# A change to a kernel

A Trainium2 kernel in raw Bass. Each change is traced through the code before it is run; then its result is given, and at the end why.

## The inputs

From the reference program:

~~~python
kernel_name = 'mk_seq_postln_d1_jaxref_r4_98ecc4'
~~~

The reference program's inputs, by name, type and shape:

~~~text
L0_attn_hidden: float32 [8, 512, 512]
L0_attn_time_decay: float32 [512]
L0_attn_time_first: float32 [512]
L0_attn_time_mix_key: float32 [1, 1, 512]
L0_attn_time_mix_value: float32 [1, 1, 512]
L0_attn_time_mix_receptance: float32 [1, 1, 512]
L0_attn_Wk: float32 [512, 512]
L0_attn_Wv: float32 [512, 512]
L0_attn_Wr: float32 [512, 512]
L0_attn_Wo: float32 [512, 512]
L0_ffn_router_w: float32 [8, 512]
L0_ffn_down_w: float32 [8, 16, 512]
L0_ffn_up_w: float32 [8, 512, 16]
~~~

## The kernel

This version passes the check below. Parts that the changes do not touch are left out, as marked.

~~~python
import math
from contextlib import ExitStack
import concourse.bass as bass
from concourse import mybir
F32 = mybir.dt.float32
F32R = mybir.dt.float32r
ALU = mybir.AluOpType
ACT = mybir.ActivationFunctionType
AX = mybir.AxisListType
NB, T, H = 8, 512, 512
C = H // 128
NT = T // 128
E, I = 8, 16
EI = E * I
HD = EI + E
U = NB * C
LAST = NB - 1
NEG = -1e38
EPS = 1e-5
NKT = 4
NRW = 8
CLIP = 22.0
E_CLIP = math.exp(-CLIP)
TABLES = "natural_log_exp_and_others"
def rwkv_moe_postln(nc, x, xt, vec, wk, wv, wr, wo, dr, up, tri, out):
    with ExitStack() as ctx:
        def sb(name, shape, dt=F32):
            return ctx.enter_context(nc.sbuf_tensor(name, shape, dt))
        def bank(name):
            return ctx.enter_context(nc.psum_tensor(name, [128, 512], F32))
        def sem(name):
            return ctx.enter_context(nc.semaphore(name))
        WKH, WKL = sb("WKH", [128, C, H], F32R), sb("WKL", [128, C, H], F32R)
        WVH, WVL = sb("WVH", [128, C, H], F32R), sb("WVL", [128, C, H], F32R)
        WRH, WRL = sb("WRH", [128, C, H], F32R), sb("WRL", [128, C, H], F32R)
        WO = sb("WO", [128, C, H])
        DR = sb("DR", [128, C, HD])
        UP = sb("UP", [128, H])
        IDN = sb("IDN", [128, 128])
        TRI = sb("TRI", [128, E * E])
        VEC = sb("VEC", [128, 5, C])
        CST = sb("CST", [128, 4, C])
        XT = sb("XT", [128, C, T + 1])
        XN = [sb(f"XN{i}", [128, NT, H]) for i in range(2)]
        D = sb("D", [128, C, T])
        KT = [sb(f"KT{i}", [128, T]) for i in range(NKT)]
        KH, KL = sb("KH", [128, C, T], F32R), sb("KL", [128, C, T], F32R)
        VH, VL = sb("VH", [128, C, T], F32R), sb("VL", [128, C, T], F32R)
        RH, RL = sb("RH", [128, C, T], F32R), sb("RL", [128, C, T], F32R)
        M = sb("M", [128, T + 1])
        EX = [sb(f"EX{i}", [128, 2, T]) for i in range(2)]
        NUM, DEN = sb("NUM", [128, T + 1]), sb("DEN", [128, T + 1])
        NU, DQ = sb("NU", [128, T]), sb("DQ", [128, T])
        SCR = sb("SCR", [128, C, T])
        RW = [sb(f"RW{i}", [128, T]) for i in range(NRW)]
        X1T = sb("X1T", [128, C, T])
        HS = [sb(f"HS{i}", [128, NT, HD]) for i in range(2)]
        AGT = sb("AGT", [128, T])
        GS = sb("GS", [128, 3, NT * E])
        GM = sb("GM", [128, 3, NT])
        SUM1, SQ1, LV1, RS1, NM1 = (sb(n + "1", [128, 3 * NT]) for n in ("SUM", "SQ", "LV", "RS", "NM"))
        SUM2, SQ2, LV2, RS2, NM2 = (sb(n + "2", [128, 3 * NT]) for n in ("SUM", "SQ", "LV", "RS", "NM"))
        PK = [bank("PK0"), bank("PK1")]
        PV, PR = bank("PV"), bank("PR")
        PP, PH, PT, PU = bank("PP"), bank("PH"), bank("PT"), bank("PU")
        TD, NTD, CC, QB = (CST[:, i, :] for i in range(4))
        JUNK = SCR[:, 3, :]
        def full(b, which, c):
            if which == 2:
                return D[:, c, :]
            if b == 0:
                return RW[1 + c][:, :] if which else SCR[:, c, :]
            return KT[(C * (2 * b + which) + c) % NKT][:, :]
        def xn_at(t):
            b, n = divmod(t, NT)
            return XT[:, n, 1:T + 1] if b == LAST else XN[b % 2][:, n, :]
        def col(t):
            b, n = divmod(t, NT)
            i = NT * (2 if b == LAST else b % 2) + n
            return slice(i, i + 1)
        STEPS = [(b, 0, NT) for b in range(LAST)] + [(LAST, 0, NT // 2), (LAST, NT // 2, NT)]
# ... lines 82 to 103 left out
        PARTS = [Part(k) for k in range(len(STEPS))]
        def tail_bank(t, *banks):
            return banks[t % NT][:, :]
        def projected_at(t):
            return tail_bank(t, PP, PT, PK[0], PH) if t // NT == LAST else PP[:, :]
        def turned_at(t):
            return tail_bank(t, PK[1], PV, PK[1], PV) if t // NT == LAST else PT[:, :]
        def x1t_at(t):
            b, n = divmod(t, NT)
            if b == LAST:
                return D[:, :, 128 * n:128 * n + 128]
            return X1T[:, 2 + t % 2, :].rearrange("p (c t) -> p c t", c=C)
# ... lines 116 to 119 left out
        def hs_at(t):
            p = PARTS[step_of(t)]
            return p.hs[:, t - p.tiles[0], :]
        def sems(names):
            return {n: sem("s_" + n) for n in names.split()}
        q = sems("vec ws0 ws1 ws2 wo dr up tri out0 out1 out2 out3 xt0 xt1 xt2 xt3 xn0 xn1 xn2 xn3 xm0 xm1 xm2 xm3 "
                 "cm idn etd td cc hw lw z0 "
                 "d kt hi lo k v r kc vc rc m w rl eb ea eq den p num bb c e rr t g ln f rw "
                 "wo_ res sq1 lv1 rs1 nm1 nrp tr x1t h hc gx gm gd gr gs gw gt ge gq ga gk gg "
                 "sa se sl sg sh agd agt agc up_ res2 sq2 lv2 rs2 nm2 nrm2")
        block = ctx.enter_context(nc.Block())
        SLOTS = range(U)
        def tiles_of(s):
            if s < C:
                return []
            if s < C * LAST:
                return [s - C]
            return list(range(NT * (LAST - 1), NT * LAST))[2 * (s - C * LAST):2 * (s - C * LAST) + 2]
        def batch(b):
            return 0 <= b < NB
        def gated(s):
# ... lines 141 to 144 left out
        def _(eng):
            def load_xt(b, c):
                if b:
                    eng.wait_ge(q["kt"], 3 * C * (b - 1) + 2 * C + c + 1)
                eng.dma_start(XT[:, c, 1:T + 1], xt[b, 128 * c:128 * c + 128, :]).then_inc(q[f"xt{c}"], 16)
            def load_xn(b, n):
                if b == LAST:
                    eng.wait_ge(q["kt"], 3 * C * NB)
                    eng.dma_start(XT[:, n, 1:T + 1], x[b, 128 * n:128 * n + 128, :]).then_inc(q[f"xt{n}"], 16)
                    return
                if b >= 2:
                    eng.wait_ge(q[f"out{n}"], 16 * (b - 1))
                eng.dma_start(XN[b % 2][:, n, :], x[b, 128 * n:128 * n + 128, :])\
                   .then_inc(q[f"x{'nm'[b % 2]}{n}"], 16)
            def store(b, n):
                eng.wait_ge(q["nrm2"], NT * b + n + 1)
                eng.dma_start(out[b, 128 * n:128 * n + 128, :], xn_at(NT * b + n)).then_inc(q[f"out{n}"], 16)
            def load_w(dst, src, s):
                eng.dma_start(dst[:, :, :], src.rearrange("(c p) n -> p c n", p=128)).then_inc(q[s], 16)
            eng.dma_start(VEC[:, :, :], vec).then_inc(q["vec"], 16)
            for c in range(C):
                load_xt(0, c)
            load_w(X1T, wk, "ws0")
            load_w(XN[0], wv, "ws1")
            load_w(XN[1], wr, "ws2")
            load_w(WO, wo, "wo")
            load_w(DR, dr, "dr")
            eng.dma_start(UP[:, :], up).then_inc(q["up"], 16)
            eng.dma_start(TRI[:, :], tri).then_inc(q["tri"], 16)
            for c in range(C):
                load_xt(1, c)
            for i in range(2):
                eng.wait_ge(q["lw"], i + 2)
                eng.wait_ge(q["vr"[i]], 1 + i)
                for n in range(NT):
                    load_xn(i, n)
            for c in range(C):
                load_xt(2, c)
            for b in range(1, LAST):
                for n in range(2 if b >= 2 else 0):
                    store(b - 2, n)
                for n in range(2 if b >= 2 else 0):
                    load_xn(b, n)
                for c in range(C):
                    if b + 2 <= LAST:
                        load_xt(b + 2, c)
                    elif b == LAST - 1:
                        load_xn(LAST, c)
                for n in range(2, NT if b >= 2 else 0):
                    store(b - 2, n)
                for n in range(2, NT if b >= 2 else 0):
                    load_xn(b, n)
            for b in range(LAST - 2, NB):
                for n in range(NT):
                    store(b, n)
            for n in range(NT):
                eng.wait_ge(q[f"out{n}"], 16 * NB)
        @block.tensor
        def _(eng):
            def whole(dst, stage, u, which):
                o = slice(128 * u, 128 * u + 128)
                eng.wait_ge(q[f"ws{which}"], 16)
                for c in range(C):
                    eng.wait_ge(q["kt"], C * which + c + 1)
                    last = eng.matmul(dst[:, :], stage[:, c, o], full(0, which, c), start=(c == 0), stop=(c == C - 1))
                return last
            def split(dst, weights, high, low, u, which, freed):
                b, j = divmod(u, C)
                o = slice(128 * j, 128 * j + 128)
                wh, wl = weights
                first = j == 0 if b else u == 1 + which // 2
                if first and b == 0:
                    eng.wait_ge(q["hw"], which + 1)
                    eng.wait_ge(q["lw"], which + 1)
                for c in range(C):
                    if first:
                        eng.wait_ge(q["hi"], C * (3 * b + which) + c + 1)
                    eng.matmul(dst[:, :], wh[:, c, o], high[:, c, :], start=(c == 0), stop=False)
                    eng.matmul(dst[:, :], wl[:, c, o], high[:, c, :], start=False, stop=False)
                    if first:
                        eng.wait_ge(q["lo"], C * (3 * b + which) + c + 1)
                    last = eng.matmul(dst[:, :], wh[:, c, o], low[:, c, :], start=False, stop=(c == C - 1))
                    if j == C - 1 and c < C - 1:
                        last.then_inc(q[freed], 1)
                return last
            def key(u):
                if u >= 2:
                    eng.wait_ge(q["num"], u - 1)
                last = split(PK[u % 2], (WKH, WKL), KH, KL, u, 0, "kc") if u else whole(PK[0], X1T, u, 0)
                last.then_inc(q["k"], 1)
            def value(u):
                eng.wait_ge(q["c"], u)
                last = split(PV, (WVH, WVL), VH, VL, u, 1, "vc") if u else whole(PV, XN[0], u, 1)
                last.then_inc(q["v"], 1)
            def rec(u):
                eng.wait_ge(q["rw"], u)
                last = split(PR, (WRH, WRL), RH, RL, u, 2, "rc") if u > 1 else whole(PR, XN[1], u, 2)
                last.then_inc(q["r"], 1)
            def projected(t, chunks):
                b, n = divmod(t, NT)
                for c in chunks:
                    last = eng.matmul(projected_at(t), RW[(C * b + c) % NRW][:, 128 * n:128 * n + 128], WO[:, c, :],
                                      start=(c == 0), stop=(c == C - 1))
                return last
            def project(t):
                b, n = divmod(t, NT)
                if n == 0:
                    eng.wait_ge(q["rw"], C * (b + 1))
                if t == 0:
                    eng.wait_ge(q["wo"], 16)
                else:
                    eng.wait_ge(q["res"], t)
                projected(t, range(C)).then_inc(q["wo_"], 1)
# ... lines 258 to 272 left out
            def turn(t):
                b, n = divmod(t, NT)
                if t == 0:
                    eng.wait_ge(q["idn"], 1)
                elif b < LAST:
                    eng.wait_ge(q["x1t"], t)
# ... lines 279 to 285 left out
                for c in range(C):
                    last = eng.transpose(turned_at(t)[:, 128 * c:128 * c + 128],
                                         xn_at(t)[:, 128 * c:128 * c + 128], IDN[:, :])
                last.then_inc(q["tr"], 1)
            def hidden(t):
                b, n = divmod(t, NT)
                if t == 0:
                    eng.wait_ge(q["dr"], 16)
                if b == LAST and n == 0:
                    eng.wait_ge(q["rw"], U)
# ... lines 296 to 302 left out
                for c in range(C):
                    last = eng.matmul(hidden_at(t), x1t_at(t)[:, c, :], DR[:, c, :],
                                      start=(c == 0), stop=(c == C - 1))
                last.then_inc(q["h"], 1)
            def ffn_turn(k):
                p = PARTS[k]
                eng.wait_ge(q["agd"], k + 1)
                if p.b == LAST:
                    eng.wait_ge(q["res"], NT * LAST + 3 + k - LAST)
                else:
                    eng.wait_ge(q["res2"], NT * k)
                for n in range(p.n):
                    o = slice(128 * n, 128 * n + 128)
                    last = eng.transpose(p.turned_at[:, o], p.s2[:, o], IDN[:, :])
                last.then_inc(q["agt"], 1)
            def ffn_up(t):
                b, n = divmod(t, NT)
                k = step_of(t)
                o = 128 * (t - PARTS[k].tiles[0])
                if t == 0:
                    eng.wait_ge(q["up"], 16)
                eng.wait_ge(q["agc"], k + 1)
                if b == LAST and n == 0:
                    eng.wait_ge(q["res"], t + 2)
                elif b == LAST and n >= 2:
                    eng.wait_ge(q["x1t"], t + 1)
                else:
                    eng.wait_ge(q["res2"], t)
                eng.matmul(up_at(t), PARTS[k].agt[:, o:o + 128], UP[:, :],
                           start=True, stop=True).then_inc(q["up_"], 1)
            eng.wait_ge(q["z0"], 1)
            for _ in range(5):
                eng.matmul(PP[:, :], RW[0][:, 0:128], RW[0][:, :], start=True, stop=True)
            key(0)
            value(0)
            for s in SLOTS:
                b, j = divmod(s, C)
                t2, t3 = NT * (b - 2), NT * (b - 3)
                now, past = tiles_of(s), tiles_of(s - 1)
                if s == 0:
                    rec(0)
                if s < U - 1:
                    key(s + 1)
                if j == 3 and batch(b - 2):
                    ffn_up(t2 + 1)
                if j == 0 and batch(b - 3):
                    ffn_up(t3 + 3)
                if j == 0:
                    for t in now[:1]:
                        project(t)
                if s:
                    rec(s)
                if j == 2 and batch(b - 2):
                    ffn_turn(b - 2)
                for t in past[:1]:
# ... lines 358 to 405 left out
        def _(eng):
            eng.preload_act_table_set(TABLES)
            def act(s, *a, **k):
                eng.activation(*a, **k).then_inc(q[s], 1)
            def decay_gates(u):
                j, w, ex = u % C, PK[u % 2], EX[u % 2]
                eng.wait_ge(q["w"], u + 1)
                if u >= 2:
                    eng.wait_ge(q["num"], u - 1)
                    eng.wait_ge(q["bb"], u - 1)
                    eng.wait_ge(q["e"], u - 1)
                if u == 0:
                    eng.wait_ge(q["cc"], 2)
                act("rl", ex[:, 0, :], w[:, :], ACT.Relu, scale=-1.0)
                act("rl", ex[:, 1, :], w[:, :], ACT.Relu, bias=QB[:, j:j + 1], scale=-1.0)
                act("rl", w[:, :], w[:, :], ACT.Relu)
            def decay_exps(u):
                w, ex = PK[u % 2], EX[u % 2]
                eng.wait_ge(q["rl"], 3 * u + 1)
                act("eb", ex[:, 0, :], ex[:, 0, :], ACT.Exp, scale=-1.0)
                eng.wait_ge(q["rl"], 3 * u + 3)
                act("ea", w[:, :], w[:, :], ACT.Exp, scale=-1.0)
                act("eq", ex[:, 1, :], ex[:, 1, :], ACT.Exp, bias=CLIP, scale=-1.0)
            def receptance(u):
                eng.wait_ge(q["r"], u + 1)
                act("rr", PR[:, :], PR[:, :], ACT.Relu, bias=CLIP)
                eng.wait_ge(q["rr"], u + 1)
                act("t", PR[:, :], PR[:, :], ACT.Exp, scale=-1.0)
            def log_g(u):
                eng.wait_ge(q["g"], u + 1)
                act("ln", PR[:, :], PR[:, :], ACT.Ln, scale=math.exp(CLIP))
            def factor(u):
                eng.wait_ge(q["ln"], u + 1)
                act("f", PR[:, :], PR[:, :], ACT.Exp, scale=-1.0)
            def highs(b, which, chunks=range(C)):
                high, done, freed = ((KH, "k", "kc"), (VH, "v", "vc"), (RH, "r", "rc"))[which]
                for c in chunks:
                    i = C * (3 * b + which) + c
                    eng.wait_ge(q["kt"], i + 1)
                    if b and c < C - 1:
                        eng.wait_ge(q[freed], (C - 1) * (b - 1) + c + 1)
                    elif b:
                        eng.wait_ge(q[done], C * b)
                    act("hi", high[:, c, :], full(b, which, c), ACT.Copy)
            def spread(t):
                eng.wait_ge(q["res"], t + 1)
                act("sq1", JUNK, xn_at(t), ACT.Square, bias=SUM1[:, col(t)], scale=-float(H),
                    accum_out=SQ1[:, col(t)])
                eng.wait_ge(q["sq1"], t + 1)
                act("lv1", LV1[:, col(t)], SQ1[:, col(t)], ACT.Ln, bias=EPS, scale=float(H) ** -3)
                eng.wait_ge(q["lv1"], t + 1)
                act("rs1", RS1[:, col(t)], LV1[:, col(t)], ACT.Exp, scale=-0.5)
            def spread2(t):
                eng.wait_ge(q["res2"], t + 1)
                act("sq2", JUNK, xn_at(t), ACT.Square, bias=SUM2[:, col(t)], scale=-float(H),
                    accum_out=SQ2[:, col(t)])
                eng.wait_ge(q["sq2"], t + 1)
                act("lv2", LV2[:, col(t)], SQ2[:, col(t)], ACT.Ln, bias=EPS, scale=float(H) ** -3)
                eng.wait_ge(q["lv2"], t + 1)
                act("rs2", RS2[:, col(t)], LV2[:, col(t)], ACT.Exp, scale=-0.5)
            def turned(t):
                eng.wait_ge(q["tr"], t + 1)
                if t == NT * LAST:
                    eng.wait_ge(q["lo"], 3 * C * NB)
                elif 2 <= t < NT * LAST:
                    eng.wait_ge(q["h"], t - 1)
                act("x1t", x1t_at(t), turned_at(t).rearrange("p (c t) -> p c t", c=C), ACT.Copy)
            def hidden_copy(t):
                eng.wait_ge(q["h"], t + 1)
                act("hc", hs_at(t), hidden_at(t), ACT.Copy)
            def ffn_in(k):
                p = PARTS[k]
                eng.wait_ge(q["hc"], p.tiles[-1] + 1)
                eng.wait_ge(q["agd"], min(k, LAST))
                act("sa", p.tiled(p.s1), p.hs[:, :, 0:EI], ACT.Relu, bias=CLIP)
                eng.wait_ge(q["gd"], k + 1)
# ... lines 482 to 488 left out
            def ffn_out(k):
                p = PARTS[k]
                eng.wait_ge(q["agt"], k + 1)
                eng.wait_ge(q["up_"], NT * min(k, LAST - 1))
                act("agc", p.agt, p.turned_at, ACT.Copy)
            eng.wait_ge(q["vec"], 16)
            act("etd", NTD, VEC[:, 0, :], ACT.Exp)
            for i, (stage, high) in enumerate(((X1T, WKH), (XN[0], WVH), (XN[1], WRH))):
                eng.wait_ge(q[f"ws{i}"], 16)
                if i == 2:
                    decay_gates(0)
                    decay_exps(0)
                act("hw", high[:, :, :], stage[:, :, :], ACT.Copy)
                highs(0, i)
            for s in SLOTS:
                b, j = divmod(s, C)
                t2, t3 = NT * (b - 2), NT * (b - 3)
# ... lines 506 to 509 left out
                if j == 0 and batch(b - 3):
                    spread2(t3 + 2)
                if j == 3 and batch(b - 2):
                    spread2(t2)
                if j == 2 and batch(b + 1):
                    highs(b + 1, 0, range(C if b else C - 1))
                if j == 3 and batch(b + 1):
                    highs(b + 1, 1)
                if k is not None:
                    ffn_in(k)
                if j == 2 and batch(b - 2):
                    ffn_out(b - 2)
                receptance(s)
                if j == 2 and b == 0:
                    highs(1, 0, range(C - 1, C))
                for t in past[:1]:
                    turned(t)
                if j == 3 and batch(b + 1):
                    highs(b + 1, 2, range(2))
                if s < U - 1:
                    decay_gates(s + 1)
                log_g(s)
                factor(s)
                if j == 3 and batch(b + 1):
                    highs(b + 1, 2, range(2, C))
                for t in past[1:]:
                    turned(t)
                if s < U - 1:
                    decay_exps(s + 1)
                for t in past[:1]:
                    hidden_copy(t)
                if j == 0 and batch(b - 3):
                    spread2(t3 + 3)
                if j == 3 and batch(b - 2):
                    spread2(t2 + 1)
                for t in now[:1]:
                    spread(t)
                for t in past[1:]:
                    hidden_copy(t)
            t5, t6, t7 = (NT * (LAST - i) for i in (2, 1, 0))
            spread2(t5 + 2)
# ... lines 551 to 577 left out
        def _(eng):
            def scan_max(u):
                j = u % C
                eng.wait_ge(q["k"], u + 1)
                eng.wait_ge(q["w"], u)
                eng.tensor_tensor_scan(M[:, 1:T + 1], TD[:, j:j + 1].to_broadcast([128, T]), PK[u % 2][:, :], NEG,
                                       ALU.add, ALU.max).then_inc(q["m"], 1)
            def lead(u):
                j, pk = u % C, PK[u % 2]
                eng.wait_ge(q["m"], u + 1)
                eng.scalar_tensor_tensor(out=pk[:, :], in0=pk[:, :], scalar=NTD[:, j:j + 1],
                                         in1=M[:, 0:T], op0=ALU.add, op1=ALU.subtract).then_inc(q["w"], 1)
            def scan_den(u):
                eng.wait_ge(q["eb"], u + 1)
# ... lines 592 to 595 left out
            def value_kept(u):
                b = EX[u % 2][:, 0, :]
                eng.wait_ge(q["v"], u + 1)
                eng.wait_ge(q["den"], u + 1)
                eng.tensor_tensor(b, b, PV[:, :], ALU.mult).then_inc(q["p"], 1)
            def value_now(u):
                eng.wait_ge(q["eq"], u + 1)
                eng.wait_ge(q["p"], u + 1)
                eng.tensor_tensor(PV[:, :], EX[u % 2][:, 1, :], PV[:, :], ALU.mult).then_inc(q["bb"], 1)
            def scan_num(u):
                eng.wait_ge(q["p"], u + 1)
# ... lines 607 to 609 left out
            def numerator(u):
                eng.wait_ge(q["num"], u + 1)
                eng.wait_ge(q["bb"], u + 1)
                eng.wait_ge(q["rw"], u)
                eng.tensor_tensor(NU[:, :], NUM[:, 0:T], PV[:, :], ALU.add).then_inc(q["c"], 1)
            def gate(u):
                eng.wait_ge(q["e"], u + 1)
                eng.wait_ge(q["t"], u + 1)
                eng.scalar_tensor_tensor(out=PR[:, :], in0=PR[:, :], scalar=E_CLIP, in1=DQ[:, :],
                                         op0=ALU.add, op1=ALU.mult).then_inc(q["g"], 1)
            def weigh(u):
                eng.wait_ge(q["f"], u + 1)
                eng.wait_ge(q["c"], u + 1)
                if u == 0:
                    eng.wait_ge(q["lo"], 2 * C)
                if u >= NRW:
                    eng.wait_ge(q["wo_"], NT * ((u - NRW) // C + 1))
                eng.tensor_tensor(RW[u % NRW][:, :], NU[:, :], PR[:, :], ALU.mult).then_inc(q["rw"], 1)
            def mix(b, which, c):
                eng.wait_ge(q["d"], C * b + c + 1)
                if which < 2:
                    i = C * (2 * b + which) + c
                    if i >= 2 * C + NKT:
                        eng.wait_ge(q["lo"], C * (3 * ((i - NKT) // (2 * C))) + (i - NKT) % (2 * C) + 1)
                eng.scalar_tensor_tensor(out=full(b, which, c), in0=D[:, c, :], scalar=VEC[:, 2 + which, c:c + 1],
                                         in1=XT[:, c, 0:T], op0=ALU.mult, op1=ALU.add).then_inc(q["kt"], 1)
            def mixes(b, which, *chunks):
                if batch(b):
                    for c in chunks:
                        mix(b, which, c)
            def residual(t):
                b, n = divmod(t, NT)
                if b == LAST:
                    eng.wait_ge(q[f"xt{n}"], 16 * (NB + 1))
                else:
                    eng.wait_ge(q[f"x{'nm'[b % 2]}{n}"], 16 * (b // 2 + 1))
                eng.wait_ge(q["wo_"], t + 1)
                eng.scalar_tensor_tensor(out=xn_at(t), in0=projected_at(t), scalar=1.0, in1=xn_at(t), op0=ALU.mult,
                                         op1=ALU.add, accum_out=SUM1[:, col(t)]).then_inc(q["res"], 1)
            def residual2(t):
                eng.wait_ge(q["up_"], t + 1)
                eng.scalar_tensor_tensor(out=xn_at(t), in0=up_at(t), scalar=1.0, in1=xn_at(t), op0=ALU.mult,
                                         op1=ALU.add, accum_out=SUM2[:, col(t)]).then_inc(q["res2"], 1)
            def over(a, n):
                return a.unsqueeze(2).to_broadcast([128, n, E])
            def gate_scores(k):
                p = PARTS[k]
                eng.wait_ge(q["hc"], p.tiles[-1] + 1)
                eng.tensor_reduce(p.gm[0], p.hs[:, :, EI:HD], AX.X, ALU.max).then_inc(q["gm"], 1)
                eng.wait_ge(q["gm"], k + 1)
                eng.tensor_tensor(p.tiled(p.gs[0]), p.hs[:, :, EI:HD], over(p.gm[0], p.n), ALU.subtract)\
                   .then_inc(q["gd"], 1)
            def gate_top(k):
                p = PARTS[k]
                def pick(i):
                    return p.tiled(p.gs[1]).unsqueeze(i).to_broadcast([128, p.n, E, E])
                gt, eq = (g.rearrange("p (n e f) -> p n e f", n=p.n, e=E) for g in (p.gt, p.eq))
                tri = TRI[:, :].rearrange("p (e f) -> p e f", e=E).unsqueeze(1).to_broadcast([128, p.n, E, E])
                eng.wait_ge(q["gx"], k + 1)
                eng.tensor_reduce(p.gm[1], p.tiled(p.gs[0]), AX.X, ALU.add).then_inc(q["gs"], 1)
                eng.wait_ge(q["gs"], k + 1)
                eng.reciprocal(p.gm[2], p.gm[1]).then_inc(q["gr"], 1)
                eng.wait_ge(q["gr"], k + 1)
                eng.tensor_tensor(p.tiled(p.gs[1]), p.tiled(p.gs[0]), over(p.gm[2], p.n), ALU.mult)\
                   .then_inc(q["gw"], 1)
                if k == 0:
                    eng.wait_ge(q["tri"], 16)
                eng.wait_ge(q["agt"], min(k, LAST))
                eng.wait_ge(q["gw"], k + 1)
                eng.tensor_tensor(eq, pick(2), pick(3), ALU.is_equal).then_inc(q["ge"], 1)
                eng.tensor_tensor(gt, pick(2), pick(3), ALU.is_gt).then_inc(q["gt"], 1)
                eng.wait_ge(q["ge"], k + 1)
                eng.tensor_tensor(eq, eq, tri, ALU.mult).then_inc(q["gq"], 1)
                eng.wait_ge(q["gq"], k + 1)
                eng.wait_ge(q["gt"], k + 1)
                eng.tensor_tensor(p.gt, p.gt, p.eq, ALU.add).then_inc(q["ga"], 1)
                eng.wait_ge(q["ga"], k + 1)
                eng.tensor_reduce(p.tiled(p.gs[2]), gt, AX.X, ALU.add).then_inc(q["gk"], 1)
                eng.wait_ge(q["gk"], k + 1)
                eng.scalar_tensor_tensor(out=p.gs[2], in0=p.gs[2], scalar=2.0, in1=p.gs[1],
                                         op0=ALU.is_lt, op1=ALU.mult).then_inc(q["gg"], 1)
            def silu(k):
# ... lines 692 to 697 left out
                eng.tensor_tensor(o, a, p.gs[2].unsqueeze(2).to_broadcast([128, p.n * E, I]), ALU.mult)\
                   .then_inc(q["agd"], 1)
            eng.memset(RW[0][:, :], 0.0).then_inc(q["z0"], 1)
            eng.memset(M[:, 0:1], NEG).then_inc(q["z0"], 1)
            eng.memset(DEN[:, 0:1], 0.0).then_inc(q["z0"], 1)
            eng.memset(NUM[:, 0:1], 0.0).then_inc(q["z0"], 1)
            eng.wait_ge(q["z0"], 4)
            eng.wait_ge(q["etd"], 1)
            eng.tensor_scalar(TD, NTD, -1.0, None, ALU.mult).then_inc(q["td"], 1)
            eng.wait_ge(q["td"], 1)
            eng.tensor_tensor(CC, TD, VEC[:, 1, :], ALU.add).then_inc(q["cc"], 1)
            eng.wait_ge(q["cc"], 1)
            eng.tensor_scalar(QB, CC, -1.0, CLIP, ALU.mult, ALU.add).then_inc(q["cc"], 1)
            stages = ((X1T, WKH, WKL), (XN[0], WVH, WVL), (XN[1], WRH, WRL))
            def low_weights(i):
                stage, high, low = stages[i]
                eng.wait_ge(q["hw"], i + 1)
                eng.tensor_tensor(low[:, :, :], stage[:, :, :], high[:, :, :].bitcast(F32), ALU.subtract)\
                   .then_inc(q["lw"], 1)
            mixes(0, 0, 0, 1, 2, 3)
            mixes(0, 1, 0, 1, 2, 3)
            scan_max(0)
            lead(0)
            mixes(0, 2, 0, 1, 2, 3)
            low_weights(0)
            low_weights(1)
            for s in SLOTS:
                b, j = divmod(s, C)
                t2, t3 = NT * (b - 2), NT * (b - 3)
# ... lines 727 to 733 left out
                for t in past[1:]:
                    residual(t)
                if j == 0 and batch(b - 3):
                    residual2(t3 + 3)
                if j == 2 and b == 0:
                    mixes(1, 0, 3)
                if s < U - 1:
                    scan_max(s + 1)
                    lead(s + 1)
                if k is not None:
                    gate_top(k)
                if j == 2:
                    mixes(b + 1, 1, 0, 1)
                if j == 3:
                    if batch(b - 2):
                        residual2(t2 + 1)
                    mixes(b + 1, 2, 0, 1)
                gate(s)
                if j == 1 and b:
                    mixes(b + 1, 0, 3)
                if j == 2:
                    mixes(b + 1, 1, 2)
                if j == 3:
                    mixes(b + 1, 2, 2)
                weigh(s)
                for t in now[:1]:
                    residual(t)
                if j == 0 and b:
                    mixes(b + 1, 0, 0, 1, 2)
                if s == 1:
                    mixes(1, 0, 0, 1, 2)
                    low_weights(2)
                if j == 2:
                    mixes(b + 1, 1, 3)
                    if batch(b - 2):
                        residual2(t2)
                if j == 3:
# ... lines 771 to 799 left out
        def _(eng):
            def difference(b, c):
                if b == 0 and c == 0:
                    eng.wait_ge(q["cm"], 1)
                eng.wait_ge(q[f"xt{c}"], 16 * (b + 1))
                if b == 1:
                    eng.wait_ge(q["r"], 2)
                if b:
                    eng.wait_ge(q["lo"], 3 * C * (b - 1) + 2 * C + c + 1)
                eng.tensor_tensor(D[:, c, :], XT[:, c, 1:T + 1], XT[:, c, 0:T], ALU.subtract).then_inc(q["d"], 1)
            def lows(b, which, chunks=range(C)):
                hi, lo = ((KH, KL), (VH, VL), (RH, RL))[which]
                for c in chunks:
                    i = C * (3 * b + which) + c
                    eng.wait_ge(q["hi"], i + 1)
                    eng.tensor_tensor(lo[:, c, :], full(b, which, c), hi[:, c, :].bitcast(F32), ALU.subtract)\
                       .then_inc(q["lo"], 1)
            def denominator(u):
                eng.wait_ge(q["den"], u + 1)
                eng.wait_ge(q["eq"], u + 1)
                eng.wait_ge(q["g"], u)
                eng.tensor_tensor(DQ[:, :], DEN[:, 0:T], EX[u % 2][:, 1, :], ALU.add).then_inc(q["e"], 1)
            def normalise(t):
                eng.wait_ge(q["rs1"], t + 1)
                eng.tensor_scalar(NM1[:, col(t)], SUM1[:, col(t)], RS1[:, col(t)], -1.0 / H, ALU.mult, ALU.mult)\
                   .then_inc(q["nm1"], 1)
                eng.wait_ge(q["nm1"], t + 1)
                eng.tensor_scalar(xn_at(t), xn_at(t), RS1[:, col(t)], NM1[:, col(t)], ALU.mult, ALU.add)\
                   .then_inc(q["nrp"], 1)
            def normalise2(t):
                eng.wait_ge(q["rs2"], t + 1)
                eng.tensor_scalar(NM2[:, col(t)], SUM2[:, col(t)], RS2[:, col(t)], -1.0 / H, ALU.mult, ALU.mult)\
                   .then_inc(q["nm2"], 1)
                eng.wait_ge(q["nm2"], t + 1)
                eng.tensor_scalar(xn_at(t), xn_at(t), RS2[:, col(t)], NM2[:, col(t)], ALU.mult, ALU.add)\
                   .then_inc(q["nrm2"], 1)
            eng.memset(XT[:, :, 0:1], 0.0).then_inc(q["cm"], 1)
            eng.memset(IDN[:, :], 0.0).then_inc(q["cm"], 1)
            eng.wait_ge(q["cm"], 2)
            eng.affine_select(out=IDN[:, :], in_=IDN[:, :], compare_op=ALU.not_equal, fill=1.0, base=0,
                              pattern=[[-1, 128]], channel_multiplier=1).then_inc(q["idn"], 1)
            for c in range(C):
                difference(0, c)
            lows(0, 0)
            lows(0, 1)
            lows(0, 2, range(1))
            for s in SLOTS:
                b, j = divmod(s, C)
                t2, t3 = NT * (b - 2), NT * (b - 3)
                now, past = tiles_of(s), tiles_of(s - 1)
                denominator(s)
                if s == 0:
                    lows(0, 2, range(1, C))
                for t in past[1:]:
                    normalise(t)
                if j == (0 if b else 1) and batch(b + 1):
                    for c in range(C):
                        difference(b + 1, c)
                if j == 0 and batch(b - 3):
                    normalise2(t3 + 2)
                    normalise2(t3 + 3)
                if j == 2 and batch(b + 1):
                    lows(b + 1, 0)
                if j == 3 and batch(b + 1):
                    lows(b + 1, 1)
                if j == 3 and batch(b - 2):
                    normalise2(t2)
                    normalise2(t2 + 1)
# ... lines 868 to 885 left out
def kernel(L0_attn_hidden, L0_attn_time_decay, L0_attn_time_first, L0_attn_time_mix_key,
# ... lines 887 to 909 left out
    args = [nc.dram_tensor("in_" + n, a.shape, mybir.dt.from_np(a.dtype), kind="ExternalInput").ap()
            for n, a in arrays.items()]
    out = nc.dram_tensor("out_0", (NB, T, H), F32, kind="ExternalOutput").ap()
# ... lines 913 to 916 left out
~~~

## The check

Each version is built for the chip and then run in the instruction-level simulator with its race detector on. The run must end, and the outputs must be finite and agree with the reference within bounds. A version can fail by a data race, a semaphore race, a deadlock, NaN or inf, wrong values, a read of memory that it has not written, or a refusal by the build. The simulator fills memory that was never written with NaN and refuses most reads of bytes that still belong to an earlier tile.

## Change 1, to the kernel above

~~~diff
--- before.py
+++ after.py
@@ -66,11 +66,12 @@
         TD, NTD, CC, QB = (CST[:, i, :] for i in range(4))
         JUNK = SCR[:, 3, :]
         def full(b, which, c):
+            if b == 0:
+                early = [AGT[:, :], UP[:, :]] + [h[:, :, :].rearrange("p n h -> p (n h)")[:, 0:T] for h in HS]
+                return (SCR[:, c, :], RW[C + c][:, :], early[c])[which]
             if which == 2:
                 return D[:, c, :]
-            if b == 0:
-                return RW[1 + c][:, :] if which else SCR[:, c, :]
-            return KT[(C * (2 * b + which) + c) % NKT][:, :]
+            return KT[(C * (2 * (b - 1) + which) + c) % NKT][:, :]
         def xn_at(t):
             b, n = divmod(t, NT)
             return XT[:, n, 1:T + 1] if b == LAST else XN[b % 2][:, n, :]
@@ -123,7 +124,7 @@
         def sems(names):
             return {n: sem("s_" + n) for n in names.split()}
         q = sems("vec ws0 ws1 ws2 wo dr up tri out0 out1 out2 out3 xt0 xt1 xt2 xt3 xn0 xn1 xn2 xn3 xm0 xm1 xm2 xm3 "
-                 "cm idn etd td cc hw lw z0 "
+                 "cm idn etd td cc hw lw z0 d0 "
                  "d kt hi lo k v r kc vc rc m w rl eb ea eq den p num bb c e rr t g ln f rw "
                  "wo_ res sq1 lv1 rs1 nm1 nrp tr x1t h hc gx gm gd gr gs gw gt ge gq ga gk gg "
                  "sa se sl sg sh agd agt agc up_ res2 sq2 lv2 rs2 nm2 nrm2")
@@ -159,25 +160,27 @@
             def store(b, n):
                 eng.wait_ge(q["nrm2"], NT * b + n + 1)
                 eng.dma_start(out[b, 128 * n:128 * n + 128, :], xn_at(NT * b + n)).then_inc(q[f"out{n}"], 16)
-            def load_w(dst, src, s):
-                eng.dma_start(dst[:, :, :], src.rearrange("(c p) n -> p c n", p=128)).then_inc(q[s], 16)
+            def load_w(dst, src, s, lo=0, hi=H):
+                eng.dma_start(dst[:, :, lo:hi], src.rearrange("(c p) n -> p c n", p=128)[:, :, lo:hi])\
+                   .then_inc(q[s], 16)
             eng.dma_start(VEC[:, :, :], vec).then_inc(q["vec"], 16)
             for c in range(C):
                 load_xt(0, c)
-            load_w(X1T, wk, "ws0")
-            load_w(XN[0], wv, "ws1")
-            load_w(XN[1], wr, "ws2")
-            load_w(WO, wo, "wo")
-            load_w(DR, dr, "dr")
-            eng.dma_start(UP[:, :], up).then_inc(q["up"], 16)
-            eng.dma_start(TRI[:, :], tri).then_inc(q["tri"], 16)
+            for lo, hi in ((0, 128), (128, 256), (256, H)):
+                load_w(X1T, wk, "ws0", lo, hi)
+                load_w(XN[0], wv, "ws1", lo, hi)
+                load_w(XN[1], wr, "ws2", lo, hi)
             for c in range(C):
                 load_xt(1, c)
+            load_w(WO, wo, "wo")
+            load_w(DR, dr, "dr", 0, HD)
+            eng.dma_start(TRI[:, :], tri).then_inc(q["tri"], 16)
             for i in range(2):
                 eng.wait_ge(q["lw"], i + 2)
-                eng.wait_ge(q["vr"[i]], 1 + i)
+                eng.wait_ge(q["vr"[i]], C)
                 for n in range(NT):
                     load_xn(i, n)
+            eng.dma_start(UP[:, :], up).then_inc(q["up"], 16)
             for c in range(C):
                 load_xt(2, c)
             for b in range(1, LAST):
@@ -203,26 +206,27 @@
         def _(eng):
             def whole(dst, stage, u, which):
                 o = slice(128 * u, 128 * u + 128)
-                eng.wait_ge(q[f"ws{which}"], 16)
+                eng.wait_ge(q[f"ws{which}"], 16 * (min(u, 2) + 1))
                 for c in range(C):
-                    eng.wait_ge(q["kt"], C * which + c + 1)
+                    if u == 0:
+                        eng.wait_ge(q["kt"], C * which + c + 1)
                     last = eng.matmul(dst[:, :], stage[:, c, o], full(0, which, c), start=(c == 0), stop=(c == C - 1))
                 return last
             def split(dst, weights, high, low, u, which, freed):
                 b, j = divmod(u, C)
                 o = slice(128 * j, 128 * j + 128)
                 wh, wl = weights
-                first = j == 0 if b else u == 1 + which // 2
-                if first and b == 0:
+                first = j == 0
+                if u == C:
                     eng.wait_ge(q["hw"], which + 1)
                     eng.wait_ge(q["lw"], which + 1)
                 for c in range(C):
                     if first:
-                        eng.wait_ge(q["hi"], C * (3 * b + which) + c + 1)
+                        eng.wait_ge(q["hi"], C * (3 * (b - 1) + which) + c + 1)
                     eng.matmul(dst[:, :], wh[:, c, o], high[:, c, :], start=(c == 0), stop=False)
                     eng.matmul(dst[:, :], wl[:, c, o], high[:, c, :], start=False, stop=False)
                     if first:
-                        eng.wait_ge(q["lo"], C * (3 * b + which) + c + 1)
+                        eng.wait_ge(q["lo"], C * (3 * (b - 1) + which) + c + 1)
                     last = eng.matmul(dst[:, :], wh[:, c, o], low[:, c, :], start=False, stop=(c == C - 1))
                     if j == C - 1 and c < C - 1:
                         last.then_inc(q[freed], 1)
@@ -230,15 +234,15 @@
             def key(u):
                 if u >= 2:
                     eng.wait_ge(q["num"], u - 1)
-                last = split(PK[u % 2], (WKH, WKL), KH, KL, u, 0, "kc") if u else whole(PK[0], X1T, u, 0)
+                last = split(PK[u % 2], (WKH, WKL), KH, KL, u, 0, "kc") if u >= C else whole(PK[u % 2], X1T, u, 0)
                 last.then_inc(q["k"], 1)
             def value(u):
                 eng.wait_ge(q["c"], u)
-                last = split(PV, (WVH, WVL), VH, VL, u, 1, "vc") if u else whole(PV, XN[0], u, 1)
+                last = split(PV, (WVH, WVL), VH, VL, u, 1, "vc") if u >= C else whole(PV, XN[0], u, 1)
                 last.then_inc(q["v"], 1)
             def rec(u):
                 eng.wait_ge(q["rw"], u)
-                last = split(PR, (WRH, WRL), RH, RL, u, 2, "rc") if u > 1 else whole(PR, XN[1], u, 2)
+                last = split(PR, (WRH, WRL), RH, RL, u, 2, "rc") if u >= C else whole(PR, XN[1], u, 2)
                 last.then_inc(q["r"], 1)
             def projected(t, chunks):
                 b, n = divmod(t, NT)
@@ -334,14 +338,13 @@
             for _ in range(5):
                 eng.matmul(PP[:, :], RW[0][:, 0:128], RW[0][:, :], start=True, stop=True)
             key(0)
+            key(1)
             value(0)
             for s in SLOTS:
                 b, j = divmod(s, C)
                 t2, t3 = NT * (b - 2), NT * (b - 3)
                 now, past = tiles_of(s), tiles_of(s - 1)
-                if s == 0:
-                    rec(0)
-                if s < U - 1:
+                if 0 < s < U - 1:
                     key(s + 1)
                 if j == 3 and batch(b - 2):
                     ffn_up(t2 + 1)
@@ -350,8 +353,7 @@
                 if j == 0:
                     for t in now[:1]:
                         project(t)
-                if s:
-                    rec(s)
+                rec(s)
                 if j == 2 and batch(b - 2):
                     ffn_turn(b - 2)
                 for t in past[:1]:
@@ -440,11 +442,10 @@
             def highs(b, which, chunks=range(C)):
                 high, done, freed = ((KH, "k", "kc"), (VH, "v", "vc"), (RH, "r", "rc"))[which]
                 for c in chunks:
-                    i = C * (3 * b + which) + c
-                    eng.wait_ge(q["kt"], i + 1)
-                    if b and c < C - 1:
-                        eng.wait_ge(q[freed], (C - 1) * (b - 1) + c + 1)
-                    elif b:
+                    eng.wait_ge(q["kt"], C * (3 * b + which) + c + 1)
+                    if b > 1 and c < C - 1:
+                        eng.wait_ge(q[freed], (C - 1) * (b - 2) + c + 1)
+                    elif b > 1:
                         eng.wait_ge(q[done], C * b)
                     act("hi", high[:, c, :], full(b, which, c), ACT.Copy)
             def spread(t):
@@ -466,7 +467,7 @@
             def turned(t):
                 eng.wait_ge(q["tr"], t + 1)
                 if t == NT * LAST:
-                    eng.wait_ge(q["lo"], 3 * C * NB)
+                    eng.wait_ge(q["lo"], 3 * C * LAST)
                 elif 2 <= t < NT * LAST:
                     eng.wait_ge(q["h"], t - 1)
                 act("x1t", x1t_at(t), turned_at(t).rearrange("p (c t) -> p c t", c=C), ACT.Copy)
@@ -493,13 +494,13 @@
                 act("agc", p.agt, p.turned_at, ACT.Copy)
             eng.wait_ge(q["vec"], 16)
             act("etd", NTD, VEC[:, 0, :], ACT.Exp)
-            for i, (stage, high) in enumerate(((X1T, WKH), (XN[0], WVH), (XN[1], WRH))):
-                eng.wait_ge(q[f"ws{i}"], 16)
-                if i == 2:
-                    decay_gates(0)
-                    decay_exps(0)
+            def high_weights(i):
+                stage, high = ((X1T, WKH), (XN[0], WVH), (XN[1], WRH))[i]
+                eng.wait_ge(q[f"ws{i}"], 48)
                 act("hw", high[:, :, :], stage[:, :, :], ACT.Copy)
-                highs(0, i)
+            decay_gates(0)
+            decay_exps(0)
+            high_weights(0)
             for s in SLOTS:
                 b, j = divmod(s, C)
                 t2, t3 = NT * (b - 2), NT * (b - 3)
@@ -512,7 +513,7 @@
                 if j == 3 and batch(b - 2):
                     spread2(t2)
                 if j == 2 and batch(b + 1):
-                    highs(b + 1, 0, range(C if b else C - 1))
+                    highs(b + 1, 0)
                 if j == 3 and batch(b + 1):
                     highs(b + 1, 1)
                 if k is not None:
@@ -520,8 +521,6 @@
                 if j == 2 and batch(b - 2):
                     ffn_out(b - 2)
                 receptance(s)
-                if j == 2 and b == 0:
-                    highs(1, 0, range(C - 1, C))
                 for t in past[:1]:
                     turned(t)
                 if j == 3 and batch(b + 1):
@@ -536,6 +535,8 @@
                     turned(t)
                 if s < U - 1:
                     decay_exps(s + 1)
+                if s < 2:
+                    high_weights(s + 1)
                 for t in past[:1]:
                     hidden_copy(t)
                 if j == 0 and batch(b - 3):
@@ -620,16 +621,17 @@
             def weigh(u):
                 eng.wait_ge(q["f"], u + 1)
                 eng.wait_ge(q["c"], u + 1)
-                if u == 0:
-                    eng.wait_ge(q["lo"], 2 * C)
                 if u >= NRW:
                     eng.wait_ge(q["wo_"], NT * ((u - NRW) // C + 1))
                 eng.tensor_tensor(RW[u % NRW][:, :], NU[:, :], PR[:, :], ALU.mult).then_inc(q["rw"], 1)
             def mix(b, which, c):
-                eng.wait_ge(q["d"], C * b + c + 1)
-                if which < 2:
-                    i = C * (2 * b + which) + c
-                    if i >= 2 * C + NKT:
+                if b:
+                    eng.wait_ge(q["d"], C // 2 + C * (b - 1) + c + 1)
+                else:
+                    eng.wait_ge(q["d0" if c % 2 else "d"], c // 2 + 1)
+                if b and which < 2:
+                    i = C * (2 * (b - 1) + which) + c
+                    if i >= NKT:
                         eng.wait_ge(q["lo"], C * (3 * ((i - NKT) // (2 * C))) + (i - NKT) % (2 * C) + 1)
                 eng.scalar_tensor_tensor(out=full(b, which, c), in0=D[:, c, :], scalar=VEC[:, 2 + which, c:c + 1],
                                          in1=XT[:, c, 0:T], op0=ALU.mult, op1=ALU.add).then_inc(q["kt"], 1)
@@ -708,19 +710,20 @@
             eng.tensor_tensor(CC, TD, VEC[:, 1, :], ALU.add).then_inc(q["cc"], 1)
             eng.wait_ge(q["cc"], 1)
             eng.tensor_scalar(QB, CC, -1.0, CLIP, ALU.mult, ALU.add).then_inc(q["cc"], 1)
-            stages = ((X1T, WKH, WKL), (XN[0], WVH, WVL), (XN[1], WRH, WRL))
-            def low_weights(i):
-                stage, high, low = stages[i]
-                eng.wait_ge(q["hw"], i + 1)
-                eng.tensor_tensor(low[:, :, :], stage[:, :, :], high[:, :, :].bitcast(F32), ALU.subtract)\
-                   .then_inc(q["lw"], 1)
-            mixes(0, 0, 0, 1, 2, 3)
-            mixes(0, 1, 0, 1, 2, 3)
+            def difference(c):
+                eng.wait_ge(q[f"xt{c}"], 16)
+                if c == 1:
+                    eng.wait_ge(q["cm"], 1)
+                eng.tensor_tensor(D[:, c, :], XT[:, c, 1:T + 1], XT[:, c, 0:T], ALU.subtract).then_inc(q["d0"], 1)
+            difference(1)
+            mixes(0, 0, 0, 1)
+            difference(3)
+            mixes(0, 0, 2, 3)
+            mixes(0, 1, 0, 1)
             scan_max(0)
             lead(0)
+            mixes(0, 1, 2, 3)
             mixes(0, 2, 0, 1, 2, 3)
-            low_weights(0)
-            low_weights(1)
             for s in SLOTS:
                 b, j = divmod(s, C)
                 t2, t3 = NT * (b - 2), NT * (b - 3)
@@ -735,13 +738,13 @@
                     residual(t)
                 if j == 0 and batch(b - 3):
                     residual2(t3 + 3)
-                if j == 2 and b == 0:
-                    mixes(1, 0, 3)
                 if s < U - 1:
                     scan_max(s + 1)
                     lead(s + 1)
                 if k is not None:
                     gate_top(k)
+                if s == 1:
+                    mixes(1, 0, 0, 1, 2)
                 if j == 2:
                     mixes(b + 1, 1, 0, 1)
                 if j == 3:
@@ -749,7 +752,7 @@
                         residual2(t2 + 1)
                     mixes(b + 1, 2, 0, 1)
                 gate(s)
-                if j == 1 and b:
+                if j == 1:
                     mixes(b + 1, 0, 3)
                 if j == 2:
                     mixes(b + 1, 1, 2)
@@ -760,9 +763,6 @@
                     residual(t)
                 if j == 0 and b:
                     mixes(b + 1, 0, 0, 1, 2)
-                if s == 1:
-                    mixes(1, 0, 0, 1, 2)
-                    low_weights(2)
                 if j == 2:
                     mixes(b + 1, 1, 3)
                     if batch(b - 2):
@@ -802,16 +802,13 @@
                 if b == 0 and c == 0:
                     eng.wait_ge(q["cm"], 1)
                 eng.wait_ge(q[f"xt{c}"], 16 * (b + 1))
-                if b == 1:
-                    eng.wait_ge(q["r"], 2)
-                if b:
-                    eng.wait_ge(q["lo"], 3 * C * (b - 1) + 2 * C + c + 1)
+                if b >= 2:
+                    eng.wait_ge(q["lo"], 3 * C * (b - 2) + 2 * C + c + 1)
                 eng.tensor_tensor(D[:, c, :], XT[:, c, 1:T + 1], XT[:, c, 0:T], ALU.subtract).then_inc(q["d"], 1)
             def lows(b, which, chunks=range(C)):
                 hi, lo = ((KH, KL), (VH, VL), (RH, RL))[which]
                 for c in chunks:
-                    i = C * (3 * b + which) + c
-                    eng.wait_ge(q["hi"], i + 1)
+                    eng.wait_ge(q["hi"], C * (3 * (b - 1) + which) + c + 1)
                     eng.tensor_tensor(lo[:, c, :], full(b, which, c), hi[:, c, :].bitcast(F32), ALU.subtract)\
                        .then_inc(q["lo"], 1)
             def denominator(u):
@@ -838,23 +835,27 @@
             eng.wait_ge(q["cm"], 2)
             eng.affine_select(out=IDN[:, :], in_=IDN[:, :], compare_op=ALU.not_equal, fill=1.0, base=0,
                               pattern=[[-1, 128]], channel_multiplier=1).then_inc(q["idn"], 1)
-            for c in range(C):
-                difference(0, c)
-            lows(0, 0)
-            lows(0, 1)
-            lows(0, 2, range(1))
+            difference(0, 0)
+            difference(0, 2)
+            def low_weights(i):
+                stage, high, low = ((X1T, WKH, WKL), (XN[0], WVH, WVL), (XN[1], WRH, WRL))[i]
+                eng.wait_ge(q["hw"], i + 1)
+                eng.tensor_tensor(low[:, :, :], stage[:, :, :], high[:, :, :].bitcast(F32), ALU.subtract)\
+                   .then_inc(q["lw"], 1)
             for s in SLOTS:
                 b, j = divmod(s, C)
                 t2, t3 = NT * (b - 2), NT * (b - 3)
                 now, past = tiles_of(s), tiles_of(s - 1)
                 denominator(s)
-                if s == 0:
-                    lows(0, 2, range(1, C))
                 for t in past[1:]:
                     normalise(t)
-                if j == (0 if b else 1) and batch(b + 1):
+                if j == 0 and batch(b + 1):
                     for c in range(C):
                         difference(b + 1, c)
+                if s < 2:
+                    low_weights(s)
+                if s == 1:
+                    low_weights(2)
                 if j == 0 and batch(b - 3):
                     normalise2(t3 + 2)
                     normalise2(t3 + 3)
~~~

### Trace

1. The diff, hunk by hunk.
 - `full`: batch 0 operands become SCR[c], RW[4+c], and AGT/UP/HS0/HS1. KT serves batches 1 and up.
 - `sems`: adds `d0`.
 - DMA queue: `load_w` takes column ranges. X1T, XN[0] and XN[1] are each loaded in three pieces on `ws0`, `ws1`, `ws2`. `load_xt(1)` moves up, UP moves down, and the XN loads wait `v`/`r` >= 4.
 - Tensor: `whole` serves u = 0..3 and `split` u >= 4. `key(1)` joins the prologue.
 - Scalar: `highs` starts at batch 1 with shifted `freed` counts, and `high_weights` is spread over the prologue and slots 0 and 1. `turned` waits `lo` >= 84.
 - Vector: `mix` waits are rebased, differences 1 and 3 of batch 0 are added, `low_weights` is removed, and mixes are reordered.
 - GpSimd: differences 0 and 2 of batch 0, `lows` from batch 1, `low_weights` in slots 0 and 1.

2. Operands of batch 0. HS is [128, 4, 136], so its flat row has 544 elements and `[:, 0:T]` takes 512 of them. All four choices are [128, 512] fp32 in SBUF. SCR, RW[4..7], AGT, UP and HS are written by `mixes(0, which, ...)` on Vector. `whole` at u = 0 waits `kt` >= C*which + c + 1, and later u follow on the same queue. The counts match the issue order: four keys, four values, four receptances. No unwritten read here.

3. Can `weigh(4)` overwrite RW[4] under `value(0..3)`? It waits `c` >= 5, and `numerator(4)` comes after `value_kept(4)` with `v` >= 5. The skill page "TensorE: Matmul & The Clock Gate" says matmuls complete in program order, so `value(3)` is over. The removed `lo` wait in `weigh(0)` protected RW[1..4] for `lows`; batch 0 has no `lows` now. HS is first overwritten by `hidden_copy(0)`, which waits `h` >= 1, from a matmul in slot 5, after `rec(3)`. UP is loaded after `eng.wait_ge(q["vr"[i]], C)` with i = 1, so `r` >= 4 and `rec(3)` is complete. Closed by that line.

4. Staging buffers. XN[0] is read by `value(0..3)`, `high_weights(1)` and `low_weights(1)`. Its reload waits `lw` >= 2 and `v` >= 4. XN[1] waits `lw` >= 3 and `r` >= 4. X1T is overwritten by `turned(0)`, which waits `tr` >= 1. That transpose is queued after `key(4)`, which waits `hw` >= 1 and `lw` >= 1. All readers are covered.

5. Batch 0 differences. GpSimd gives `d` = 1 for c = 0 and 2 for c = 2. Vector gives `d0` = 1 for c = 1 and 2 for c = 3. `mix(0, ·, c)` waits c // 2 + 1 on the matching semaphore: 1, 1, 2, 2. For b = 1 the wait is 2 + c + 1 = 3..6, and for b = 7 it is 2 + 24 + c + 1 = 27..30, the last total being 30. Column zero of XT is covered for c = 1 and 3 by the `cm` wait before `difference(1)`.

6. D and XT in batch 1. `load_xt(1, c)` waits `kt` >= 9 + c, so `mix(0, 2, c)` is done. GpSimd then waits `xt{c}` >= 32 and writes D[c]. For b = 2 it waits `lo` >= 8 + c + 1, which is `lows(1, 2, c)` in the new numbering. For b = 7: 60 + 8 + c + 1 = 69 + c, `lows(6, 2, c)`. Total `lo` = 7 * 12 = 84, equal to the `turned` wait 3*C*LAST.

7. KT ring. `mix(1, 0, c)` has i = c < 4, so no wait, on unused buffers. `mix(1, 1, c)` has i = 4 + c and waits `lo` >= c + 1. For b = 2, which = 0, i = 8 + c: `lo` >= 5 + c, the lows of values of batch 1. Correct. `highs(2, 0, c)` waits `kc` >= c + 1 for c < 3, first raised by `key(7)`, and `k` >= 8 for c = 3; `highs(1)` has no earlier reader.

8. Is there a cycle in slots 0 to 2? `mixes(1, 1, 0)` in Vector slot 2 waits `lo` >= 1. GpSimd gets there after `denominator(2)`, whose `g` >= 2 came in slot 1. It needs `hi` >= 1, from `highs(1, 0)`, which stands before `receptance(2)` and needs `kt` 13..16, issued in Vector slot 1. `low_weights(2)` needs `hw` >= 3 after `decay_exps(2)`, fed by `lead(2)` in Vector slot 1; `gate(1)` needs only `denominator(1)`, which precedes it. No cycle on the printed lines.

9. The split weight loads. The queue runs
 `for lo, hi in ((0, 128), (128, 256), (256, H)):` with `load_w(X1T, wk, "ws0", lo, hi)`.
 No wait stands between the three trips. Three DMAs can be in flight together, each with `.then_inc(q[s], 16)` on one semaphore. The reader is `eng.wait_ge(q[f"ws{which}"], 16 * (min(u, 2) + 1))`: 16 for `key(0)`, 32 for `key(1)`, 48 afterwards. Does 16 mean that columns 0:128 have landed?

10. The Trainium skill, in "DMA: Bandwidth & Descriptors", says each participating engine posts its own part of the 16, completion is not FIFO per issuing engine, and two DMAs in flight on one semaphore can satisfy a wait with the later one's early increments. So `ws0` >= 16 can be met by, say, 14 from piece one and 2 from piece two. The same holds for 32. Only 48 is the full total and unambiguous. `ws1` and `ws2` repeat the pattern in `value(0)`, `value(1)`, `rec(0)` and `rec(1)`.

11. Does another order separate the pieces? Before the weights the queue holds only VEC and `load_xt(0, c)`, which wait on nothing, and between the pieces nothing waits either. The `kt` waits of `whole` concern activations. For comparison, `xt{c}` reloads wait `kt` past their own consumer. XN loads use separate `xn` and `xm` names by parity, and intermediate `out{n}` waits occur before the next store on that name. The old `ws` semaphores carried a single DMA each. The first intermediate waits that several outstanding DMAs can meet are those of `whole`.

12. Weighing. The buffer reuse, rebased counts and slot order hold on the printed lines. The fault is the partial waits on `ws0`, `ws1`, `ws2`, met first at `key(0)` on every schedule, since the increments are unordered by construction. The same gap is an unordered read of X1T, but its form is a wait that different increments can meet. The forecast is a semaphore race; the residual chance of passing is that the detector treats DMAs of one queue as ordered.

Verdict before the run: it fails with a semaphore race (chance of passing: 17 in 100).

### Result

The version failed with a semaphore race.

~~~text
SemaphoreRace: PE (I-263) waits for semaphore $101 s_ws0 >= 16, which can be met by SP (I-57) (incremented it to 16) and also by SP (I-63) (incremented it to 48): on hardware the wait may pass after either.
~~~

## Trying a fix

Steps 9 and 10 found this fault. PE (I-263) is the wait of `key(0)` for `s_ws0` >= 16; SP's I-57 and I-63 are two of three in-flight pieces sharing it. `ws1` and `ws2` repeat the slip. Each piece needs its own semaphore.

~~~diff
--- before.py
+++ after.py
@@ -124,5 +124,6 @@
         def sems(names):
             return {n: sem("s_" + n) for n in names.split()}
-        q = sems("vec ws0 ws1 ws2 wo dr up tri out0 out1 out2 out3 xt0 xt1 xt2 xt3 xn0 xn1 xn2 xn3 xm0 xm1 xm2 xm3 "
+        q = sems("vec ws00 ws01 ws02 ws10 ws11 ws12 ws20 ws21 ws22 "
+                 "wo dr up tri out0 out1 out2 out3 xt0 xt1 xt2 xt3 xn0 xn1 xn2 xn3 xm0 xm1 xm2 xm3 "
                  "cm idn etd td cc hw lw z0 d0 "
                  "d kt hi lo k v r kc vc rc m w rl eb ea eq den p num bb c e rr t g ln f rw "
@@ -167,8 +168,8 @@
             for c in range(C):
                 load_xt(0, c)
-            for lo, hi in ((0, 128), (128, 256), (256, H)):
-                load_w(X1T, wk, "ws0", lo, hi)
-                load_w(XN[0], wv, "ws1", lo, hi)
-                load_w(XN[1], wr, "ws2", lo, hi)
+            for piece, (lo, hi) in enumerate(((0, 128), (128, 256), (256, H))):
+                load_w(X1T, wk, f"ws0{piece}", lo, hi)
+                load_w(XN[0], wv, f"ws1{piece}", lo, hi)
+                load_w(XN[1], wr, f"ws2{piece}", lo, hi)
             for c in range(C):
                 load_xt(1, c)
@@ -207,5 +208,5 @@
             def whole(dst, stage, u, which):
                 o = slice(128 * u, 128 * u + 128)
-                eng.wait_ge(q[f"ws{which}"], 16 * (min(u, 2) + 1))
+                eng.wait_ge(q[f"ws{which}{min(u, 2)}"], 16)
                 for c in range(C):
                     if u == 0:
@@ -497,5 +498,6 @@
             def high_weights(i):
                 stage, high = ((X1T, WKH), (XN[0], WVH), (XN[1], WRH))[i]
-                eng.wait_ge(q[f"ws{i}"], 48)
+                for piece in range(3):
+                    eng.wait_ge(q[f"ws{i}{piece}"], 16)
                 act("hw", high[:, :, :], stage[:, :, :], ACT.Copy)
             decay_gates(0)
~~~

Each weight semaphore now has one DMA and only full-count waits of 16. `whole` waits for the piece holding its columns, with u = 2 and 3 sharing the last; `high_weights` waits for all three. The order of work is unchanged. Six semaphores are added, taking the printed names from 100 to 106, which should fit. The rebased counts traced in steps 3 to 8 hold on the printed lines; a second fault in omitted lines is the main remaining risk. Chance of passing: 84 in 100.

The patched version passed the check.

The pass confirms that nine semaphores with one DMA each cure the fault; the patched version was not run on a chip. The column split, the early loads and their overlap are kept, and nothing is given up but semaphores. No hunk was tested alone. The forecast's "from 100 to 106" is a miscount: the printed names number 99 before and 105 after. No other printed wait needs the same mend.

## Why change 1 failed

The rule is on the skill page "DMA: Bandwidth & Descriptors": DMAs in flight on one semaphore can fill each other's counts, and completion is not FIFO per issuing engine. A chip could therefore read stale X1T columns, so it would be harmed too (not run). Before the change each `ws` semaphore carried a single DMA, so 16 was its full total.

The trace in hindsight. The forecast was right, and steps 9 and 10 decided it. One side claim is false. Step 8 says "`gate(1)` needs only `denominator(1)`", but `gate(1)` also waits `t` >= 2, raised by `receptance(1)` on Scalar; the no-cycle finding does not depend on it. Step 4 leans on the partly left-out `turn`. The doubt in step 12, whether the detector treats DMAs of one queue as ordered, is settled for their completion increments: issue from one queue does not order those for it. The failing run stopped at the race and left the rebased counts of steps 5 to 7 untested; the patched version keeps them and passed.

To carry over. When several DMAs raise the same semaphore, as when one load is split, check every wait below the full total: unless the increments that the wait does not count are ordered after that wait, or after the increments that it counts, they can meet it.
